# A change to a kernel

A Trainium2 kernel in raw Bass. Each change is traced through the code before it is run; then its result is given, and at the end why.

## The inputs

From the reference program:

~~~python
kernel_name = 'mk_seq_postln_d1_jaxref_r8_0adee2'
~~~

The reference program's inputs, by name, type and shape:

~~~text
L0_attn_x: float32 [4, 1024, 128]
L0_attn_Wq: float32 [128, 128]
L0_attn_Wk: float32 [128, 128]
L0_attn_Wv: float32 [128, 128]
L0_attn_Wo: float32 [128, 128]
L0_attn_Wg1: float32 [128, 8]
L0_attn_Wg2: float32 [8, 128]
L0_attn_ln_w: float32 [128]
L0_attn_ln_b: float32 [128]
L0_ffn_gate_w: float32 [128, 8]
L0_ffn_Wg: float32 [8, 128, 352]
L0_ffn_Wu: float32 [8, 128, 352]
L0_ffn_Wd: float32 [8, 352, 128]
L0_ffn_Sg: float32 [128, 176]
L0_ffn_Su: float32 [128, 176]
L0_ffn_Sd: float32 [176, 128]
~~~

## The kernel

This version passes the check below. Parts that the changes do not touch are left out, as marked.

~~~python
import math
from contextlib import ExitStack
import numpy as np
import concourse.bass as bass
from concourse import mybir
TOKENS, CH, HEADS, HD = 4096, 128, 16, 8
P = 128
H = P // 2
TILES = TOKENS // P
SEQ = 1024
BATCH_TILES = SEQ // P
EPS = 1e-5
U = 4
EXPERTS, TOP, INNER, SHARED = 8, 2, 352, 176
IC = 3
SC = 2
SLOTS = 2 * P
REGION = TOKENS + SLOTS
SLOT_TILES = (TOP * TOKENS + EXPERTS * (SLOTS - 1)) // SLOTS
DUMMY = SLOT_TILES - TOP * TOKENS // SLOTS
ROW = 132
DEST, WEIGHT = 128, 129
# ... lines 23 to 30 stand in the diff
YROWS = TOP * TOKENS + (EXPERTS + DUMMY) * SLOTS
# ... lines 32 to 46 left out
             "countdown": np.tile(EXPERTS - np.arange(EXPERTS)[None, :], (P, 1)),
# ... lines 48 to 59 left out
    rows = np.zeros(((EXPERTS + DUMMY) * SLOTS, ROW), np.int32)
# ... lines 61 to 66 left out
_, CONST_AT = constants()
CONST_W = sum(w for _, w in CONST_AT.values())
def build(nc, x, xT, Wqkv, Wg1T, Wg2, Wo, ln, gate_w, Wg, Wu, Wd, Sgu, Sd, consts, halves, indices, pads, out):
    f32, f16, i32, u32 = mybir.dt.float32, mybir.dt.float16, mybir.dt.int32, mybir.dt.uint32
    ALU, ACT, AX = mybir.AluOpType, mybir.ActivationFunctionType, mybir.AxisListType
    ctx = ExitStack()
    with ctx:
        sb = lambda n, s, d=f32: ctx.enter_context(nc.sbuf_tensor(n, s, d))
        ps = lambda n, s, d=f32: ctx.enter_context(nc.psum_tensor(n, s, d))
        sem = lambda n: ctx.enter_context(nc.semaphore(n))
        const_sb = sb("const_sb", [P, CONST_W])
        C = lambda k: const_sb[:, CONST_AT[k][0]:CONST_AT[k][0] + CONST_AT[k][1]]
        half = sb("half", [P, 2 * P + EXPERTS], f16)
        earlier_tokens, all_ones, first_places = half[:, 0:P], half[:, P:2 * P], half[:, 2 * P:]
# ... lines 81 to 93 left out
        router_w_hi = sb("router_w_hi", [P, EXPERTS], f16)
        router_w_lo = sb("router_w_lo", [P, EXPERTS], f16)
        silu_warm = sb("silu_warm", [P, 1])
        x_sb = sb("x_sb", [P, TILES, P])
        x1_rows = sb("x1_rows", [P, TILES, TOP, ROW])
        x1T = sb("x1T", [P, 2, TOKENS], f16)
# ... lines 100 to 105 left out
        v_spread = sb("v_spread", [P, VR, 2, 8, 32])
        masked_energies = sb("masked_energies", [P, 2, 4, 256])
# ... lines 108 to 110 left out
        gated_out = sb("gated_out", [P, 2, P])
        squares_out = sb("squares_out", [P, P])
        stat = sb("stat", [P, 2, 3])
        var_eps = sb("var_eps", [P, 2])
        rstd = sb("rstd", [P, 2, 2])
        x1_shift = sb("x1_shift", [P, 2])
        x_plus = sb("x_plus", [P, 2, P])
# ... lines 118 to 123 left out
        chosen = sb("chosen", [P, 2, R + 1, EXPERTS], f16)
# ... lines 125 to 137 left out
        real_tiles = sb("real_tiles", [P, U], i32)
# ... lines 139 to 145 stand in the diff
        w_down = sb("w_down", [P, EXPERTS, IC * P])
        w_hi_flat, w_lo_flat = (w[:, :, :, :].rearrange("p e g n -> p (e g n)") for w in (w_hi, w_lo))
# ... lines 148 to 156 stand in the diff
        silu_gate = arena[:, n:n + 2 * IC * SLOTS].rearrange("p (a c n) -> p a c n", a=2, c=IC)
        n += 2 * IC * SLOTS
        hidden_T = arena[:, n:n + 2 * IC * SLOTS].rearrange("p (a c n) -> p a c n", a=2, c=IC)
        n += 2 * IC * SLOTS
# ... lines 161 to 168 stand in the diff
        final_parts = sb("final_parts", [P, TILES, 6])
# ... lines 170 to 173 left out
        rows = nc.dram_tensor("rows", [(EXPERTS + 1) * REGION, ROW], f32).ap()
        ydram = nc.dram_tensor("ydram", [YROWS, P], f32).ap()
        b_in = ps("b_in", [P, 512])
        b_turn = ps("b_turn", [P, 512])
        b_es = ps("b_es", [P, 4, 512])
# ... lines 179 to 182 left out
        gate_ps = b_turn[:, 2 * P:3 * P]
# ... lines 184 to 193 stand in the diff
        sum_banks = [None] * SUMS_ON_DVE + [b_in[:, :], b_es[:, 3, :], b_turn[:, :], b_o[:, :], b_es[:, 0, :]]
        up_banks = [(b_es[:, 0, :], b_es[:, 1, :], b_es[:, 2, :]), (b_es[:, 3, :], b_turn[:, :], b_o[:, :])]
# ... lines 196 to 202 stand in the diff
        setup_dve = sem("setup_dve")
        setup_pool = sem("setup_pool")
        shared_w_padded = sem("shared_w_padded")
        weights_padded = sem("weights_padded")
# ... lines 207 to 210 left out
        v_done = sem("v_done")
# ... lines 212 to 218 left out
        products_masked = sem("products_masked")
        state_added = sem("state_added")
# ... lines 221 to 226 stand in the diff
        x_biased = sem("x_biased")
        x_summed = sem("x_summed")
# ... lines 229 to 231 left out
        x1_done = sem("x1_done")
        x1T_hi_done = sem("x1T_hi_done")
        x1T_lo_done = sem("x1T_lo_done")
        logits_read = sem("logits_read")
        marks_summed = sem("marks_summed")
        countdown_set = sem("countdown_set")
        route_step = sem("route_step")
        choice_marked = sem("choice_marked")
# ... lines 240 to 242 left out
        rank_read = sem("rank_read")
        placed = sem("placed")
        destinations_set = sem("destinations_set")
        table_step = sem("table_step")
        table_made = sem("table_made")
        table_loaded = sem("table_loaded")
        fill_rows_stored = sem("fill_rows_stored")
        dummy_rows_stored = sem("dummy_rows_stored")
        shared_gate_done = sem("shared_gate_done")
        shared_up_done = sem("shared_up_done")
        shared_silu_done = sem("shared_silu_done")
        shared_hidden_done = sem("shared_hidden_done")
        shared_y_done = sem("shared_y_done")
# ... lines 256 to 277 left out
        masked = [sem(f"masked{r}") for r in range(2)]
        slots_loaded = [sem(f"slots_loaded{k}") for k in range(U)]
        rows_scattered = [sem(f"rows_scattered{k}") for k in range(R)]
        yscaled = [sem(f"yscaled{k}") for k in range(U)]
# ... lines 282 to 301 stand in the diff
            for i in range(peel):
# ... lines 303 to 315 left out
        def _(sp):
# ... lines 317 to 323 left out
            for b in range(4):
                sp.dma_start(x_sb[:, 8 * b:8 * b + 8, :], x[SEQ * b:SEQ * (b + 1), :].rearrange("(t p) c -> p t c", p=P)).then_inc(x_loaded, 16)
            sp.dma_start(rows[EXPERTS * REGION:EXPERTS * REGION + DUMMY * SLOTS, :], pads[EXPERTS * SLOTS:, :]).then_inc(dummy_rows_stored, 16)
# ... lines 327 to 343 stand in the diff
                if t % 2 == 0:
                    load_ffn(t // 2 - XR // 2)
            sp.wait_ge(table_made, 1)
# ... lines 347 to 354 stand in the diff
            sp.wait_ge(fill_rows_stored, 16 * EXPERTS)
# ... lines 356 to 387 left out
        def _(pe):
# ... lines 389 to 410 left out
                nc.tensor.transpose(b_turn[:, 0:P], roped[:, t % KR, P:2 * P], C("identity"))
                nc.tensor.transpose(b_turn[:, P:2 * P], roped[:, t % KR, 0:P], C("identity")).then_inc(turned, 1)
# ... lines 413 to 434 left out
            def attend(t):
# ... lines 436 to 447 left out
                for j in range(2):
                    for c in range(2):
                        for g in range(4):
                            scores = masked_energies[:, t % 2, g, P * c + H * j:P * c + H * j + H]
# ... lines 452 to 457 stand in the diff
                    return
                if tile(s - 3):
                    pe.wait_ge(x_summed, s - 2)
# ... lines 461 to 464 left out
                if quad_ranked(s - 1) is not None:
                    pe.wait_ge(rank_read, quad_ranked(s - 1) + 1)
                last = None
# ... lines 468 to 496 stand in the diff
                if tile(s - 2):
# ... lines 498 to 519 stand in the diff
                    pe.wait_ge(gate_tanh_done, TILES); pe.wait_ge(turns_copied, TILES)
                if q == 1:
                    pe.wait_ge(gated, TILES)
                pe.wait_ge(shared_hidden_done, 2 * q + 2)
                if q >= 2:
# ... lines 525 to 532 stand in the diff
            nc.tensor.matmul(b_p[:, 0:P], C("center"), wo_scaled[:, :], start=True, stop=True)
# ... lines 534 to 539 left out
            for s in range(LAST_STEP + 1):
                bank_p(s)
                proj(s + 3)
                attend(s - 1)
# ... lines 544 to 557 stand in the diff
# ... lines 558 to 561 left out
                for b in range(2):
                    mm = nc.tensor.transpose(slots_T_ps[:, b * P:(b + 1) * P], slot_rows[:, k, b, 0:P], C("identity"))
# ... lines 564 to 613 left out
                nc.tensor.matmul(sum_banks[q], C("identity"), group(x_sb, q), start=True, stop=False, skip_group_check=True)
            for q in range(SUMS_ON_DVE, FINALS):
                pe.wait_ge(results_loaded[q], 32)
                nc.tensor.matmul(sum_banks[q], C("identity"), group(y0, q), start=False, stop=False, skip_group_check=True)
                nc.tensor.matmul(sum_banks[q], C("identity"), group(y1, q), start=False, stop=True, skip_group_check=True).then_inc(results_summed, 1)
        @block.scalar
        def _(act):
# ... lines 621 to 644 left out
            def turns_copy(t):
# ... lines 646 to 653 left out
                if tile(t - GR):
                    act.wait_ge(gated, t - GR + 1)
                nc.scalar.activation(gate_tanh[:, t % GR, :], gate_ps, ACT.Tanh, scale=0.5).then_inc(gate_tanh_done, 1)
# ... lines 657 to 663 stand in the diff
                if tile(t - 1):
# ... lines 665 to 671 stand in the diff
                act.wait_ge(x1_shift_done, t + 1)
                both = x_plus[:, t % 2, :].unsqueeze(1).broadcast_to([P, TOP, P])
                nc.scalar.activation(x1_rows[:, t, :, 0:P], both, ACT.Identity, scale=rstd[:, 1 - t % 2, 1:2], bias=x1_shift[:, t % 2:t % 2 + 1]).then_inc(x1_done, 1)
            def weigh(g):
                act.wait_ge(gap_done, g + 1)
                nc.scalar.activation(gap_tanh[:, :], gap[:, g % 2, :], ACT.Tanh, scale=0.5).then_inc(gap_tanh_done, 1)
                act.wait_ge(gap_tanh_done, g + 1)
                for c in range(TOP):
                    ins = nc.scalar.activation(x1_rows[:, R * g:R * g + R, c, WEIGHT:WEIGHT + 1], gap_tanh[:, :].unsqueeze(2), ACT.Copy,
                                               scale=(0.5, -0.5)[c], bias=0.5)
# ... lines 682 to 699 stand in the diff
            nc.scalar.activation(w_gate[:, :], b_p[:, P:2 * P], ACT.Copy).then_inc(setup_act, 1)
            nc.scalar.activation(rhs2[:, P:], b_p[:, 0:P], ACT.Copy, scale=math.sqrt(CH)).then_inc(setup_act, 1)
# ... lines 702 to 705 left out
            for s in range(LAST_STEP + 1):
# ... lines 707 to 713 left out
                normalise(s - 3)
# ... lines 715 to 726 stand in the diff
# ... lines 727 to 762 left out
        def _(dve):
# ... lines 764 to 783 left out
            def mask(t, r):
                if not tile(t):
                    return
                dve.wait_ge(products_done if r else energies_done, t + 1)
                if tile(t - 2):
                    dve.wait_ge(attended, t - 1)
                tri = C("tri").unsqueeze(1).unsqueeze(1).broadcast_to([P, 2, 4, H])
                nc.vector.tensor_tensor(masked_energies[:, t % 2, 2 * r:2 * r + 2, :].rearrange("p c (b n) -> p c b n", n=H),
                                        b_es[:, 2 * r:2 * r + 2, 0:256].rearrange("p c (b n) -> p c b n", n=H), tri, ALU.mult).then_inc(masked[r], 1)
            def mask_products(t):
                if not tile(t):
                    return
                dve.wait_ge(products_done, t + 1)
                if tile(t - 2):
                    dve.wait_ge(attended, t - 1); dve.wait_ge(state_added, t - 1 - (t - 1) // BATCH_TILES)
                nc.vector.tensor_tensor(products[:, t % 2, :, :], products_ps.rearrange("p (a n) -> p a n", a=2),
                                        C("own").unsqueeze(1).broadcast_to([P, 2, P]), ALU.mult).then_inc(products_masked, 1)
            def gate(t):
                if not tile(t):
                    return
                dve.wait_ge(attended, t + 1); dve.wait_ge(gate_tanh_done, t + 1)
                if tile(t - 2):
                    dve.wait_ge(bank_p_written, t - 1)
                nc.vector.scalar_tensor_tensor(out=gated_out[:, t % 2, :], in0=gate_tanh[:, t % GR, :], scalar=1.0, in1=outT,
                                               op0=ALU.add, op1=ALU.mult).then_inc(gated, 1)
            def add_x(t):
                if not tile(t):
                    return
                if t % R == 0:
                    dve.wait_ge(x_biased, t // R + 1)
# ... lines 814 to 820 stand in the diff
                    return
                dve.wait_ge(powers_done, t + 2); dve.wait_ge(x1_moments, t + 1)
                nc.vector.scalar_tensor_tensor(out=x1_shift[:, t % 2:t % 2 + 1], in0=stat[:, 1 - t % 2, 1:2], scalar=-1.0, in1=rstd[:, 1 - t % 2, 1:2],
                                               op0=ALU.mult, op1=ALU.mult).then_inc(x1_shift_done, 1)
            def x_stats(t):
                if not tile(t):
                    return
                dve.wait_ge(x_summed, t + 1)
                nc.vector.bn_stats(moment_parts[:, t % 2, :], x_plus[:, t % 2, :]).then_inc(x1_stats, 1)
            def x_moments(t):
                if not tile(t):
                    return
                dve.wait_ge(x1_stats, t + 1)
                nc.vector.bn_aggr(stat[:, 1 - t % 2, 1:3], moment_parts[:, t % 2, :]).then_inc(x1_moments, 1)
            def x1T_lo(t):
# ... lines 836 to 852 stand in the diff
                route(nc.vector.tensor_reduce(top_score[:, :], is_top[:, :, :], AX.X, ALU.max))
                route(nc.vector.tensor_tensor(one_hot[:, g % 2, 0, :, :], countdown, wide(top_score[:, :]), ALU.is_equal))
                nc.vector.scalar_tensor_tensor(out=rest_logits[:, :, :], in0=one_hot[:, g % 2, 0, :, :], scalar=FAR_BELOW, in1=logits,
# ... lines 856 to 861 stand in the diff
                route(nc.vector.tensor_reduce(top_score[:, :], is_top[:, :, :], AX.X, ALU.max))
                route(nc.vector.tensor_tensor(one_hot[:, g % 2, 1, :, :], countdown, wide(top_score[:, :]), ALU.is_equal))
            def mark(g):
# ... lines 865 to 868 left out
                if g < QUADS - 1:
                    dve.wait_ge(choice_marked, g + 1)
# ... lines 871 to 877 stand in the diff
                dve.wait_ge(rank_read, g + 1)
                with nc.allow_low_precision("whole numbers below 2^24, exact in either type"):
                    nc.vector.tensor_reduce(place[:, g, :, :], picked_places[:, :, :, :], AX.X, ALU.add).then_inc(placed, 1)
            def shared_add(q):
# ... lines 882 to 896 stand in the diff
                    nc.vector.tensor_tensor(shared_lo[:, :, 0:SHARED], shared_staged[:, :, :], shared_hi[:, :, 0:SHARED], ALU.subtract).then_inc(weights_lo_done, 1)
# ... lines 898 to 911 stand in the diff
                chain(nc.vector.tensor_copy(tile_sums[0][:, :], tiles_int[:, :]))
                for n in range(3):
                    d = 1 << n
# ... lines 915 to 920 stand in the diff
                chain(nc.vector.tensor_reduce(entry[:, 1:2], ended_tiles[:, :], AX.X, ALU.add))
# ... lines 922 to 927 left out
                chain(nc.vector.tensor_scalar(real_tiles[:, :], C("countdown")[:, EXPERTS - U:], tile_sums[3][:, EXPERTS - 1:], -1.0, ALU.add, ALU.add))
# ... lines 929 to 933 left out
            nc.vector.tensor_copy(countdown_ps, C("countdown")).then_inc(countdown_set, 1)
# ... lines 935 to 939 left out
            nc.vector.memset(w_lo_rows[:, :, INNER:], 0.0).then_inc(weights_padded, 1)
            nc.vector.memset(shared_hi[:, :, SHARED:], 0.0).then_inc(weights_padded, 1)
# ... lines 942 to 953 stand in the diff
                x_stats(s - 2)
# ... lines 955 to 964 left out
                x1T_lo(s - 4)
# ... lines 966 to 983 stand in the diff
# ... lines 984 to 1033 left out
            final_scale(FINALS - 1)
# ... lines 1035 to 1041 stand in the diff
            nc.gpsimd.memset(x1_rows[:, :, :, P:], 0.0).then_inc(setup_pool, 1)
# ... lines 1043 to 1078 left out
            def scatter(t, c):
                if t % R == 0 and c == 0:
                    pool.wait_ge(placed, t // R + 1); pool.wait_ge(weighed, t // R + 1); pool.wait_ge(destinations_set, 1)
                nc.gpsimd.indirect_dma_start(out=rows, out_offset=bass.IndirectOffsetOnAxis(ap=place[:, t // R, c, t % R:t % R + 1], axis=0),
                                             in_=x1_rows[:, t, c, :], in_offset=None).then_inc(rows_scattered[t % R], 16)
# ... lines 1084 to 1091 left out
            for s in range(LAST_STEP + 1):
# ... lines 1093 to 1100 left out
                if s < QUADS:
# ... lines 1102 to 1108 stand in the diff
                for b in range(2):
# ... lines 1110 to 1135 left out
        Sgu=_np.stack([f("Sg"), f("Su")], 1), Sd=f("Sd"),
# ... lines 1137 to 1147 left out
~~~

## The check

Each version is built for the chip and then run in the instruction-level simulator with its race detector on. The run must end, and the outputs must be finite and agree with the reference within bounds. A version can fail by a data race, a semaphore race, a deadlock, NaN or inf, wrong values, a read of memory that it has not written, or a refusal by the build. The simulator fills memory that was never written with NaN and refuses most reads of bytes that still belong to an earlier tile.

## Change 1, to the kernel above

~~~diff
--- before.py
+++ after.py
@@ -23,8 +23,7 @@
 R = 4
 QUADS = TILES // R
 XR, KR, TR, VR, GR, SR = 4, 4, 3, 5, 3, 3
-LAST_STEP = TILES + 5
-SPLIT_FROM = 10
+LAST_STEP = TILES
 FINALS, FT = 8, TILES // 8
 SUMS_ON_DVE = 3
 FINALS_ON_DVE = (5,)
@@ -139,7 +138,7 @@
         real_scatters = sb("real_scatters", [P, U], i32)
         tile_entries = sb("tile_entries", [P, 2], i32)
         tile_list = sb("tile_list", [1, 2 * P], i32)
-        FFN_LOADS = 16 * (3 + 2 + IC)
+        DOWN_LOADS = 16 * (3 + IC)
         ffn_staged = sb("ffn_staged", [P, EXPERTS, 2, INNER])
         w_hi = sb("w_hi", [P, EXPERTS, 2, IC * P], f16)
         w_lo = sb("w_lo", [P, EXPERTS, 2, IC * P], f16)
@@ -148,9 +147,9 @@
         w_hi_rows, w_lo_rows = (w[:, :, :, :].rearrange("p e g n -> p (e g) n") for w in (w_hi, w_lo))
         w_down_flat = w_down[:, :, :].rearrange("p e n -> p (e n)")
         shared_staged = sb("shared_staged", [P, 2, SHARED])
-        shared_hi = sb("shared_hi", [P, 2, SC * P], f16)
-        shared_lo = sb("shared_lo", [P, 2, SC * P], f16)
-        shared_w_down = sb("shared_w_down", [P, SC, P])
+        shared_hi = sb("shared_hi", [P, 2, P + H], f16)
+        shared_lo = sb("shared_lo", [P, 2, P + H], f16)
+        shared_w_down = sb("shared_w_down", [P, 1 + 2, P])
         arena = ffn_staged[:, :, :, :].rearrange("p e g n -> p (e g n)")
         slot_rows = arena[:, 0:U * 2 * ROW].rearrange("p (a b n) -> p a b n", a=U, b=2)
         n = U * 2 * ROW
@@ -161,8 +160,9 @@
         scaled_y = arena[:, n:n + U * 2 * P].rearrange("p (a b n) -> p a b n", a=U, b=2)
         slots_T = sb("slots_T", [P, 2, 2, SLOTS], f16)
         slot_meta = sb("slot_meta", [P, U, 2, 2])
-        shared_hidden_T = masked_energies[:, :, :, :].rearrange("p a b n -> p a (b n)").rearrange("p a (c n) -> p a c n", c=SC)
-        shared_silu_T = v_spread[:, 0:4, :, :, :].rearrange("p a c i n -> p (a c i n)").rearrange("p (a c n) -> p a c n", a=2, c=SC)
+        shared_hidden = masked_energies[:, :, :, :].rearrange("p a b n -> p a (b n)")
+        shared_silu = v_spread[:, 0:4, :, :, :].rearrange("p a c i n -> p (a c i n)").rearrange("p (a n) -> p a n", a=2)
+        first_rows, last_rows = slice(0, 512), slice(512, 768)
         x1_flat = x1_rows[:, :, :, :].rearrange("p t c n -> p (t c n)")
         y0 = x1_flat[:, 0:TILES * P].rearrange("p (t c) -> p t c", c=P)
         y1 = x1_flat[:, TILES * P:2 * TILES * P].rearrange("p (t c) -> p t c", c=P)
@@ -184,10 +184,14 @@
         projected_out = b_p[:, 0:2 * P]
         x1T_ps = b_p[:, 2 * P:3 * P]
         logits_ps = b_p[:, 3 * P:3 * P + R * EXPERTS]
+        last_projected_out = b_in[:, 0:2 * P]
+        last_logits_ps = b_in[:, 2 * P:2 * P + R * EXPERTS]
+        last_x1T_ps = b_es[:, 3, 0:P]
         rank_ps = b_p[:, 3 * P + R * EXPERTS:3 * P + 2 * R * EXPERTS]
         ends_ps = b_p[:, 3 * P + 2 * R * EXPERTS:3 * P + (2 * R + 1) * EXPERTS]
         countdown_ps = b_p[:, 3 * P + (2 * R + 1) * EXPERTS:3 * P + (2 * R + 2) * EXPERTS]
-        shared_up_banks = [b_es[:, n, :] for n in range(4)]
+        shared_gate_ps = [b_es[:, 0, :], b_es[:, 2, 0:256]]
+        shared_up_ps = [b_es[:, 1, :], b_es[:, 2, 256:512]]
         shared_y = [b_turn[:, :], b_o[:, :]]
         slots_T_ps = b_in[:, 0:SLOTS]
         y_ps = b_p[:, 0:SLOTS]
@@ -196,7 +200,8 @@
         weights_loaded = sem("weights_loaded")
         x_loaded = sem("x_loaded")
         indices_loaded = sem("indices_loaded")
-        ffn_loaded = sem("ffn_loaded")
+        up_loaded = sem("up_loaded")
+        down_loaded = sem("down_loaded")
         warm_zeroed = sem("warm_zeroed")
         setup_act = sem("setup_act")
         setup_products = sem("setup_products")
@@ -221,6 +226,10 @@
         attended = sem("attended")
         gated = sem("gated")
         bank_p_written = sem("bank_p_written")
+        last_projected = sem("last_projected")
+        last_turned = sem("last_turned")
+        last_logits = sem("last_logits")
+        last_ranked = sem("last_ranked")
         squares_summed = sem("squares_summed")
         var_eps_done = sem("var_eps_done")
         powers_done = sem("powers_done")
@@ -282,20 +291,19 @@
         y_scattered = [sem(f"y_scattered{k}") for k in range(U)]
         results_loaded = [sem(f"results_loaded{k}") for k in range(FINALS)]
         block = ctx.enter_context(nc.Block())
-        up_at = {TILES: 0, TILES + 1: 1, TILES + 3: 2, TILES + 5: 3}
-        down_at = {TILES + 2: 0, TILES + 4: 1}
-        UPS_IN_STEPS, DOWNS_IN_STEPS = len(up_at), len(down_at)
+        high_halves_at = {3 + n: n - 1 for n in range(5)} | {10 + 4 * n: 4 + n for n in range(4)}
+        low_halves_at = {4 + n: n - 1 for n in range(5)}
         def tile(t):
             return 0 <= t < TILES
         def quad_routed(s):
             t = s - 5
             return t // R if tile(t) and t % R == R - 1 else None
         def rank_step(g):
-            return R * g + R - 1 + 5 + (2 if g < QUADS - 1 else 1)
+            return R * g + R - 1 + 5 + 2
         def quad_ranked(s):
             return next((g for g in range(QUADS) if rank_step(g) == s), None)
         def quad_second(s):
-            return quad_routed(s - 1) if quad_routed(s - 1) != QUADS - 1 and quad_routed(s) != QUADS - 1 else quad_routed(s)
+            return quad_routed(s - 1)
         def summed(q, n):
             return x_sb[:, FT * q + n, :] if q < SUMS_ON_DVE else sum_banks[q][:, n * P:(n + 1) * P]
         def slot_steps(eng, body, n, after, peel):
@@ -327,17 +335,18 @@
             w_down_chunks = w_down[:, :, :].rearrange("p e (c h) -> p e c h", c=IC)
             def load_ffn(part):
                 if part == 0:
-                    sp.dma_start(shared_staged[:, :, :], Sgu).then_inc(ffn_loaded, 16)
-                    sp.dma_start(ffn_staged[:, :, 0, :], Wg.rearrange("e h i -> h e i")).then_inc(ffn_loaded, 16)
+                    sp.dma_start(shared_staged[:, :, :], Sgu).then_inc(up_loaded, 16)
+                    sp.dma_start(ffn_staged[:, :, 0, :], Wg.rearrange("e h i -> h e i")).then_inc(up_loaded, 16)
+                    sp.dma_start(ffn_staged[:, :, 1, :], Wu.rearrange("e h i -> h e i")).then_inc(up_loaded, 16)
                 if part == 1:
-                    sp.dma_start(ffn_staged[:, :, 1, :], Wu.rearrange("e h i -> h e i")).then_inc(ffn_loaded, 16)
-                    sp.dma_start(shared_w_down[:, 0, :], Sd[0:P, :]).then_inc(ffn_loaded, 16)
+                    sp.dma_start(shared_w_down[:, 0, :], Sd[0:P, :]).then_inc(down_loaded, 16)
                     sp.wait_ge(shared_w_padded, 1)
-                    sp.dma_start(shared_w_down[0:SHARED - P, 1, :], Sd[P:SHARED, :]).then_inc(ffn_loaded, 16)
+                    for h in range(2):
+                        sp.dma_start(shared_w_down[H * h:H * h + SHARED - P, 1 + h, :], Sd[P:SHARED, :]).then_inc(down_loaded, 16)
                 if part == 2:
                     for c in range(IC):
                         n = min(P, INNER - c * P)
-                        sp.dma_start(w_down_chunks[0:n, :, c, :], Wd[:, c * P:c * P + n, :].rearrange("e i h -> i e h")).then_inc(ffn_loaded, 16)
+                        sp.dma_start(w_down_chunks[0:n, :, c, :], Wd[:, c * P:c * P + n, :].rearrange("e i h -> i e h")).then_inc(down_loaded, 16)
             for t in range(XR, TILES):
                 sp.wait_ge(turned, t - XR + 1)
                 sp.dma_start(xT_ring[:, t % XR, :], xT[:, t * P:(t + 1) * P]).then_inc(xT_loaded[t % XR], 16)
@@ -347,8 +356,9 @@
             for e in range(EXPERTS):
                 end = sp.value_load(ends[0:1, e:e + 1], min_val=0, max_val=EXPERTS * REGION)
                 sp.dma_start(rows[bass.ds(end, SLOTS), :], pads[e * SLOTS:(e + 1) * SLOTS, :]).then_inc(fill_rows_stored, 16)
-            sp.wait_ge(table_made, 2)
-            sp.dma_start(tile_list[0:1, :], tile_entries[:, :]).then_inc(table_loaded, 16)
+                if e == EXPERTS // 2 - 1:
+                    sp.wait_ge(table_made, 2)
+                    sp.dma_start(tile_list[0:1, :], tile_entries[:, :]).then_inc(table_loaded, 16)
             sp.wait_ge(table_loaded, 16)
             for k in range(R):
                 sp.wait_ge(rows_scattered[k], 32 * QUADS)
@@ -452,6 +462,29 @@
                             mm = nc.tensor.matmul(outT[32 * g:32 * g + 32, H * c:H * c + H], v_spread[:, t % VR, c, 2 * g + j, :], scores,
                                                   start=False, stop=(j == 1), tile_position=(0, 32 * g), skip_group_check=True)
                 mm.then_inc(attended, 1)
+            def logits_of(t):
+                o = (last_logits_ps if t >= TILES - R else logits_ps)[:, (t % R) * EXPERTS:(t % R + 1) * EXPERTS]
+                xh, xl = x1T[:, 0, t * P:(t + 1) * P], x1T[:, 1, t * P:(t + 1) * P]
+                nc.tensor.matmul(o, xh, router_w_hi[:, :], start=True, stop=False)
+                nc.tensor.matmul(o, xl, router_w_hi[:, :], start=False, stop=False)
+                return nc.tensor.matmul(o, xh, router_w_lo[:, :], start=False, stop=True)
+            def rank_of(g):
+                pe.wait_ge(choice_marked, g + 1)
+                if g:
+                    pe.wait_ge(marks_summed, g)
+                marks = chosen[:, g % 2, 0:R, :].rearrange("p t e -> p (t e)")
+                earlier_marks = chosen[:, g % 2, R:, :].broadcast_to([P, R, EXPERTS])
+                nc.tensor.matmul(rank_ps, earlier_tokens, marks, start=True, stop=True)
+                for d in range(1, R):
+                    nc.tensor.matmul(rank_ps[:, d * EXPERTS:], all_ones, marks[:, 0:(R - d) * EXPERTS], start=False, stop=True, skip_group_check=True)
+                ranks = rank_ps.rearrange("p (t e) -> p t e", e=EXPERTS)
+                nc.tensor.matmul(ranks, all_ones, first_places.unsqueeze(1).broadcast_to([P, R, EXPERTS]), start=False, stop=True, skip_group_check=True)
+                last = nc.tensor.matmul(ranks, all_ones, earlier_marks, start=False, stop=True, skip_group_check=True)
+                if g == QUADS - 1:
+                    for t in range(R + 1):
+                        nc.tensor.matmul(ends_ps, all_ones, chosen[:, g % 2, t, :], start=(t == 0), stop=False)
+                    last = nc.tensor.matmul(ends_ps, all_ones, first_places, start=False, stop=True)
+                return last
             def bank_p(s):
                 routed = quad_routed(s - 1)
                 if not (tile(s - 2) or tile(s - 5) or quad_ranked(s) is not None):
@@ -468,29 +501,9 @@
                 if s == 5:
                     pe.wait_ge(setup_dve, 6)
                 if tile(s - 5):
-                    t = s - 5
-                    o = logits_ps[:, (t % R) * EXPERTS:(t % R + 1) * EXPERTS]
-                    xh, xl = x1T[:, 0, t * P:(t + 1) * P], x1T[:, 1, t * P:(t + 1) * P]
-                    nc.tensor.matmul(o, xh, router_w_hi[:, :], start=True, stop=False)
-                    nc.tensor.matmul(o, xl, router_w_hi[:, :], start=False, stop=False)
-                    last = nc.tensor.matmul(o, xh, router_w_lo[:, :], start=False, stop=True)
-                ranked = quad_ranked(s)
-                if ranked is not None:
-                    pe.wait_ge(choice_marked, ranked + 1)
-                    if ranked:
-                        pe.wait_ge(marks_summed, ranked)
-                    marks = chosen[:, ranked % 2, 0:R, :].rearrange("p t e -> p (t e)")
-                    earlier_marks = chosen[:, ranked % 2, R:, :].broadcast_to([P, R, EXPERTS])
-                    nc.tensor.matmul(rank_ps, earlier_tokens, marks, start=True, stop=True)
-                    for d in range(1, R):
-                        nc.tensor.matmul(rank_ps[:, d * EXPERTS:], all_ones, marks[:, 0:(R - d) * EXPERTS], start=False, stop=True, skip_group_check=True)
-                    ranks = rank_ps.rearrange("p (t e) -> p t e", e=EXPERTS)
-                    nc.tensor.matmul(ranks, all_ones, first_places.unsqueeze(1).broadcast_to([P, R, EXPERTS]), start=False, stop=True, skip_group_check=True)
-                    last = nc.tensor.matmul(ranks, all_ones, earlier_marks, start=False, stop=True, skip_group_check=True)
-                    if ranked == QUADS - 1:
-                        for t in range(R + 1):
-                            nc.tensor.matmul(ends_ps, all_ones, chosen[:, ranked % 2, t, :], start=(t == 0), stop=False)
-                        last = nc.tensor.matmul(ends_ps, all_ones, first_places, start=False, stop=True)
+                    last = logits_of(s - 5)
+                if quad_ranked(s) is not None:
+                    last = rank_of(quad_ranked(s))
                 if tile(s - 4):
                     pe.wait_ge(x1_done, s - 3)
                     last = nc.tensor.transpose(x1T_ps, x1_rows[:, s - 4, 0, 0:P], C("identity"))
@@ -498,22 +511,37 @@
                     pe.wait_ge(gated, s - 1)
                     last = nc.tensor.matmul(projected_out, gated_out[:, s % 2, :], rhs2[:, :], start=True, stop=True)
                 last.then_inc(bank_p_written, 1)
-            def shared_up(q):
-                if q == 0:
+            def project_last():
+                pe.wait_ge(v_done, TILES); pe.wait_ge(gated, TILES)
+                nc.tensor.matmul(last_projected_out, gated_out[:, (TILES - 1) % 2, :], rhs2[:, :], start=True, stop=True).then_inc(last_projected, 1)
+            def turn_last(t):
+                pe.wait_ge(products_masked, TILES); pe.wait_ge(x1_done, t + 1)
+                pe.wait_ge(x1T_hi_done, t); pe.wait_ge(x1T_lo_done, t)
+                nc.tensor.transpose(last_x1T_ps, x1_rows[:, t, 0, 0:P], C("identity")).then_inc(last_turned, 1)
+            def logits_last(t):
+                pe.wait_ge(x1T_hi_done, t + 1); pe.wait_ge(x1T_lo_done, t + 1)
+                if t == TILES - R:
+                    pe.wait_ge(x_summed, TILES); pe.wait_ge(squares_summed, TILES)
+                logits_of(t).then_inc(last_logits, 1)
+            def shared_up(q, c):
+                if q == 0 and c == 0:
                     pe.wait_ge(weights_hi_done, 1); pe.wait_ge(weights_lo_done, 1)
-                    pe.wait_ge(weights_padded, 4); pe.wait_ge(ffn_loaded, FFN_LOADS)
-                    pe.wait_ge(masked[0], TILES); pe.wait_ge(masked[1], TILES); pe.wait_ge(products_masked, TILES)
-                pe.wait_ge(x1T_lo_done, R * q + R); pe.wait_ge(x1T_hi_done, R * q + R)
-                for c in range(SC):
-                    if q:
-                        pe.wait_ge(shared_hidden_done, 2 * q - 1 + c)
-                    for gu in range(2):
-                        bank = shared_up_banks[2 * gu + c]
-                        w, wlo = shared_hi[:, gu, c * P:(c + 1) * P], shared_lo[:, gu, c * P:(c + 1) * P]
-                        xh, xl = x1T[:, 0, q * 512:(q + 1) * 512], x1T[:, 1, q * 512:(q + 1) * 512]
-                        nc.tensor.matmul(bank, w, xh, start=True, stop=False)
-                        nc.tensor.matmul(bank, w, xl, start=False, stop=False)
-                        nc.tensor.matmul(bank, wlo, xh, start=False, stop=True).then_inc(shared_up_done if gu else shared_gate_done, 1)
+                    pe.wait_ge(weights_padded, 4); pe.wait_ge(down_loaded, DOWN_LOADS)
+                    pe.wait_ge(masked[0], TILES); pe.wait_ge(masked[1], TILES)
+                if c == 0:
+                    pe.wait_ge(x1T_lo_done, R * q + R); pe.wait_ge(x1T_hi_done, R * q + R)
+                if q:
+                    pe.wait_ge(shared_hidden_done, 2 * q - 1 + c)
+                for gu, ps_of in enumerate((shared_gate_ps, shared_up_ps)):
+                    for n, (w, part) in enumerate(((shared_hi, 0), (shared_hi, 1), (shared_lo, 0))):
+                        if c == 0:
+                            mm = nc.tensor.matmul(ps_of[0], w[:, gu, 0:P], x1T[:, part, q * 512:(q + 1) * 512], start=(n == 0), stop=(n == 2))
+                        else:
+                            for h in range(2):
+                                mm = nc.tensor.matmul(ps_of[1][H * h:H * h + H, :], w[:, gu, P:], x1T[:, part, q * 512 + 256 * h:q * 512 + 256 * h + 256],
+                                                      start=(n == 0), stop=(n == 2), tile_position=(0, H * h), skip_group_check=True)
+                    if c == 0 or gu:
+                        mm.then_inc(shared_up_done if gu else shared_gate_done, 1)
             def shared_down(q):
                 k = q % 2
                 if q == 0:
@@ -525,8 +553,8 @@
                     pe.wait_ge(shared_added, q - 1)
                 for n in range(4):
                     o = shared_y[k][:, n * P:(n + 1) * P]
-                    nc.tensor.matmul(o, shared_hidden_T[:, k, 0, n * P:(n + 1) * P], shared_w_down[:, 0, :], start=True, stop=False)
-                    mm = nc.tensor.matmul(o, shared_hidden_T[:, k, 1, n * P:(n + 1) * P], shared_w_down[:, 1, :], start=False, stop=True)
+                    nc.tensor.matmul(o, shared_hidden[:, k, n * P:(n + 1) * P], shared_w_down[:, 0, :], start=True, stop=False)
+                    mm = nc.tensor.matmul(o, shared_hidden[:, k, 512 + (n % 2) * P:512 + (n % 2 + 1) * P], shared_w_down[:, 1 + n // 2, :], start=False, stop=True)
                 mm.then_inc(shared_y_done, 1)
             proj(0)
             pe.wait_ge(setup_dve, 3)
@@ -544,14 +572,30 @@
                 energies(s)
                 products_of(s)
                 turn(s + 1)
-                if s in up_at:
-                    shared_up(up_at[s])
-                if s in down_at:
-                    shared_down(down_at[s])
-            for q in range(DOWNS_IN_STEPS, QUADS - 1):
-                shared_down(q)
-                if q + 2 < QUADS:
-                    shared_up(q + 2)
+            shared_up(0, 0)
+            project_last()
+            turn_last(TILES - 3)
+            shared_up(0, 1)
+            shared_up(1, 0)
+            turn_last(TILES - 2)
+            logits_last(TILES - 4)
+            logits_last(TILES - 3)
+            pe.wait_ge(logits_read, QUADS - 1); pe.wait_ge(x1T_lo_done, TILES - 3)
+            rank_of(QUADS - 2).then_inc(last_ranked, 1)
+            shared_down(0)
+            turn_last(TILES - 1)
+            logits_last(TILES - 2)
+            shared_up(1, 1)
+            logits_last(TILES - 1)
+            shared_up(2, 0)
+            shared_down(1)
+            pe.wait_ge(rank_read, QUADS - 1)
+            rank_of(QUADS - 1).then_inc(last_ranked, 1)
+            shared_up(2, 1)
+            for q in range(3, QUADS):
+                shared_up(q, 0)
+                shared_down(q - 1)
+                shared_up(q, 1)
             def slot_turn(i, j, lag):
                 ok, t, k, r = stage(i, j, lag)
                 if not ok:
@@ -657,7 +701,7 @@
             def x1T_hi(t):
                 if not tile(t):
                     return
-                nc.scalar.activation(x1T[:, 0, t * P:(t + 1) * P], x1T_ps, ACT.Copy).then_inc(x1T_hi_done, 1)
+                nc.scalar.activation(x1T[:, 0, t * P:(t + 1) * P], last_x1T_ps if t > TILES - 4 else x1T_ps, ACT.Copy).then_inc(x1T_hi_done, 1)
             def squares(t):
                 if not tile(t):
                     return
@@ -665,7 +709,7 @@
                     act.wait_ge(squares_summed, t)
                 if tile(t - 2):
                     act.wait_ge(var_eps_done, t - 1)
-                nc.scalar.activation(squares_out[:, :], projected_out[:, 0:P], ACT.Square, accum_out=stat[:, t % 2, 0:1]).then_inc(squares_summed, 1)
+                nc.scalar.activation(squares_out[:, :], (last_projected_out if t == TILES - 1 else projected_out)[:, 0:P], ACT.Square, accum_out=stat[:, t % 2, 0:1]).then_inc(squares_summed, 1)
             def normalise(t):
                 if not tile(t):
                     return
@@ -682,18 +726,24 @@
                 ins.then_inc(weighed, 1)
             def split(e):
                 if e < 0:
-                    act.wait_ge(ffn_loaded, FFN_LOADS)
+                    act.wait_ge(up_loaded, 48)
                     nc.scalar.activation(shared_hi[:, :, 0:SHARED], shared_staged[:, :, :], ACT.Copy).then_inc(weights_hi_done, 1)
                 else:
                     nc.scalar.activation(w_hi[:, e, :, 0:INNER], ffn_staged[:, e, :, :], ACT.Copy).then_inc(weights_hi_done, 1)
-            def shared(q):
-                for c in range(SC):
-                    act.wait_ge(shared_gate_done, 2 * q + c + 1)
-                    if q >= 2:
-                        act.wait_ge(shared_hidden_done, 2 * (q - 2) + c + 1)
-                    elif q == 0 and c == 0:
-                        act.wait_ge(attended, TILES)
-                    nc.scalar.activation(shared_silu_T[:, q % 2, c, :], shared_up_banks[c], ACT.Silu).then_inc(shared_silu_done, 1)
+            def shared_gate(q, c):
+                if c == 0:
+                    act.wait_ge(shared_gate_done, q + 1)
+                else:
+                    act.wait_ge(shared_up_done, 2 * q + 2)
+                if q >= 2:
+                    act.wait_ge(shared_hidden_done, 2 * (q - 2) + c + 1)
+                elif q == 0 and c == 0:
+                    act.wait_ge(attended, TILES)
+                rows = last_rows if c else first_rows
+                nc.scalar.activation(shared_silu[:, q % 2, rows], shared_gate_ps[c], ACT.Silu).then_inc(shared_silu_done, 1)
+            def turned_last(t):
+                act.wait_ge(last_turned, t - (TILES - 4))
+                x1T_hi(t)
             act.wait_ge(setup_pool, 4)
             silu_qk(0); v_copy(0)
             act.wait_ge(setup_products, 1)
@@ -715,12 +765,26 @@
                 turns_copy(s + 1)
                 if quad_ranked(s + 1) is not None:
                     weigh(quad_ranked(s + 1))
-                if s >= SPLIT_FROM and (s - SPLIT_FROM) % 2 == 0 and (s - SPLIT_FROM) // 2 <= EXPERTS:
-                    split((s - SPLIT_FROM) // 2 - 1)
-                if s in up_at:
-                    shared(up_at[s])
-            for q in range(UPS_IN_STEPS, QUADS):
-                shared(q)
+                if s in high_halves_at:
+                    split(high_halves_at[s])
+            shared_gate(0, 0)
+            act.wait_ge(last_projected, 1)
+            squares(TILES - 1)
+            turned_last(TILES - 3)
+            normalise(TILES - 2)
+            shared_gate(0, 1)
+            weigh(QUADS - 2)
+            shared_gate(1, 0)
+            turned_last(TILES - 2)
+            normalise(TILES - 1)
+            turned_last(TILES - 1)
+            shared_gate(1, 1)
+            shared_gate(2, 0)
+            weigh(QUADS - 1)
+            shared_gate(2, 1)
+            for q in range(3, QUADS):
+                shared_gate(q, 0)
+                shared_gate(q, 1)
             def slots_hi(i, j, lag):
                 ok, t, k, r = stage(i, j, lag)
                 if not ok:
@@ -814,7 +878,7 @@
                 dve.wait_ge(powers_done, t + 1)
                 if tile(t - 2):
                     dve.wait_ge(x1_done, t - 1)
-                nc.vector.scalar_tensor_tensor(out=x_plus[:, t % 2, :], in0=projected_out[:, P:2 * P], scalar=rstd[:, t % 2, 0:1], in1=x_sb[:, t, :],
+                nc.vector.scalar_tensor_tensor(out=x_plus[:, t % 2, :], in0=(last_projected_out if t == TILES - 1 else projected_out)[:, P:2 * P], scalar=rstd[:, t % 2, 0:1], in1=x_sb[:, t, :],
                                                op0=ALU.mult, op1=ALU.add).then_inc(x_summed, 1)
             def x1_shifted(t):
                 if not tile(t):
@@ -836,17 +900,23 @@
                 if not tile(t):
                     return
                 dve.wait_ge(x1T_hi_done, t + 1)
-                nc.vector.tensor_tensor(x1T[:, 1, t * P:(t + 1) * P], x1T_ps, x1T[:, 0, t * P:(t + 1) * P], ALU.subtract).then_inc(x1T_lo_done, 1)
+                nc.vector.tensor_tensor(x1T[:, 1, t * P:(t + 1) * P], last_x1T_ps if t > TILES - 4 else x1T_ps, x1T[:, 0, t * P:(t + 1) * P], ALU.subtract).then_inc(x1T_lo_done, 1)
             link = [0]
             def route(ins):
                 link[0] += 1
                 ins.then_inc(route_step, 1)
                 dve.wait_ge(route_step, link[0])
             wide = lambda a: a.unsqueeze(2).broadcast_to([P, R, EXPERTS])
-            countdown = countdown_ps.unsqueeze(1).broadcast_to([P, R, EXPERTS])
-            logits = logits_ps.rearrange("p (t e) -> p t e", e=EXPERTS)
+            def countdown_of(g):
+                return (countdown_ps if g < QUADS - 2 else C("countdown")).unsqueeze(1).broadcast_to([P, R, EXPERTS])
             def choose_first(g):
-                dve.wait_ge(bank_p_written, R * g + R - 1 + 5 - 1)
+                last = g == QUADS - 1
+                if last:
+                    dve.wait_ge(last_logits, R)
+                else:
+                    dve.wait_ge(bank_p_written, R * g + R - 1 + 5 - 1)
+                logits = (last_logits_ps if last else logits_ps).rearrange("p (t e) -> p t e", e=EXPERTS)
+                countdown = countdown_of(g)
                 route(nc.vector.tensor_reduce(top_logits[:, 0, :], logits, AX.X, ALU.max))
                 route(nc.vector.tensor_tensor(is_top[:, :, :], logits, wide(top_logits[:, 0, :]), ALU.is_equal))
                 route(nc.vector.tensor_tensor(is_top[:, :, :], is_top[:, :, :], countdown, ALU.mult))
@@ -856,6 +926,7 @@
                                                op0=ALU.mult, op1=ALU.add).then_inc(logits_read, 1)
             def choose_second(g):
                 dve.wait_ge(logits_read, g + 1)
+                countdown = countdown_of(g)
                 route(nc.vector.tensor_reduce(top_logits[:, 1, :], rest_logits[:, :, :], AX.X, ALU.max))
                 route(nc.vector.tensor_tensor(is_top[:, :, :], rest_logits[:, :, :], wide(top_logits[:, 1, :]), ALU.is_equal))
                 route(nc.vector.tensor_tensor(is_top[:, :, :], is_top[:, :, :], countdown, ALU.mult))
@@ -871,7 +942,10 @@
                     with nc.allow_low_precision("whole numbers up to 32, exact in either type"):
                         nc.vector.tensor_reduce(chosen[:, 1 - g % 2, R, :], chosen[:, g % 2, :, :].rearrange("p t e -> p e t"), AX.X, ALU.add).then_inc(marks_summed, 1)
             def locate(g):
-                dve.wait_ge(bank_p_written, rank_step(g) - 1)
+                if g < QUADS - 2:
+                    dve.wait_ge(bank_p_written, rank_step(g) - 1)
+                else:
+                    dve.wait_ge(last_ranked, g - (QUADS - 3))
                 nc.vector.tensor_tensor(picked_places[:, :, :, :], one_hot[:, g % 2, :, :, :],
                                         rank_ps.rearrange("p (t e) -> p t e", e=EXPERTS).unsqueeze(1).broadcast_to([P, TOP, R, EXPERTS]),
                                         ALU.mult).then_inc(rank_read, 1)
@@ -882,15 +956,14 @@
                 dve.wait_ge(shared_y_done, q + 1); dve.wait_ge(x1_done, R * q + R)
                 nc.vector.tensor_tensor(x_sb[:, R * q:R * q + R, :], shared_y[q % 2].rearrange("p (t c) -> p t c", t=R), x1_rows[:, R * q:R * q + R, 0, 0:P],
                                         ALU.add).then_inc(shared_added, 1)
-            def shared_hidden(q):
-                if q == 0:
+            def hide(q, c):
+                if q == 0 and c == 0:
                     dve.wait_ge(attended, TILES)
-                for c in range(SC):
-                    dve.wait_ge(shared_up_done, 2 * q + c + 1); dve.wait_ge(shared_silu_done, 2 * q + c + 1)
-                    if q >= 2 and c == 0:
-                        dve.wait_ge(shared_y_done, q - 1)
-                    nc.vector.tensor_tensor(shared_hidden_T[:, q % 2, c, :], shared_silu_T[:, q % 2, c, :],
-                                            shared_up_banks[2 + c], ALU.mult).then_inc(shared_hidden_done, 1)
+                dve.wait_ge(shared_up_done, 2 * q + c + 1); dve.wait_ge(shared_silu_done, 2 * q + c + 1)
+                if q >= 2 and c == 0:
+                    dve.wait_ge(shared_y_done, q - 1)
+                rows = last_rows if c else first_rows
+                nc.vector.tensor_tensor(shared_hidden[:, q % 2, rows], shared_silu[:, q % 2, rows], shared_up_ps[c], ALU.mult).then_inc(shared_hidden_done, 1)
             def split_lo(e):
                 dve.wait_ge(weights_hi_done, e + 2)
                 if e < 0:
@@ -898,14 +971,14 @@
                 else:
                     nc.vector.tensor_tensor(w_lo[:, e, :, 0:INNER], ffn_staged[:, e, :, :], w_hi[:, e, :, 0:INNER], ALU.subtract).then_inc(weights_lo_done, 1)
             table_link = [0]
-            def table():
-                def chain(ins):
-                    table_link[0] += 1
-                    ins.then_inc(table_step, 1)
-                    dve.wait_ge(table_step, table_link[0])
-                dve.wait_ge(bank_p_written, LAST_STEP - 1)
+            def chain(ins):
+                table_link[0] += 1
+                ins.then_inc(table_step, 1)
+                dve.wait_ge(table_step, table_link[0])
+            def table_ends():
                 chain(nc.vector.tensor_copy(base[:, :], ends_ps))
                 nc.vector.tensor_copy(ends[:, :], base[:, :]).then_inc(table_made, 1)
+            def table_sums():
                 chain(nc.vector.tensor_tensor(pair_counts[:, :], base[:, :], C("first"), ALU.subtract))
                 chain(nc.vector.tensor_scalar(counts_up[:, :], pair_counts[:, :], float(SLOTS - 1), None, ALU.add))
                 chain(nc.vector.tensor_scalar(tiles_int[:, :], counts_up[:, :], SLOTS.bit_length() - 1, None, ALU.logical_shift_right))
@@ -915,6 +988,7 @@
                     nc.vector.tensor_copy(tile_sums[n + 1][:, 0:d], tile_sums[n][:, 0:d]).then_inc(table_step, 1)
                     table_link[0] += 1
                     chain(nc.vector.tensor_tensor(tile_sums[n + 1][:, d:], tile_sums[n][:, d:], tile_sums[n][:, 0:EXPERTS - d], ALU.add))
+            def table_rows():
                 chain(nc.vector.tensor_scalar(ended[:, :], tile_sums[3][:, :], C("row"), None, ALU.is_le))
                 chain(nc.vector.tensor_tensor(ended_tiles[:, :], ended[:, :], tile_sums[0][:, :], ALU.mult))
                 chain(nc.vector.tensor_reduce(entry[:, 0:1], ended[:, :], AX.X, ALU.add))
@@ -942,12 +1016,12 @@
             nc.vector.memset(shared_lo[:, :, SHARED:], 0.0).then_inc(weights_padded, 1)
             dve.wait_ge(indices_loaded, 16); dve.wait_ge(setup_pool, 4)
             nc.vector.tensor_copy(x1_rows[:, :, :, DEST:DEST + 1].bitcast(i32), destinations[:, :].rearrange("p (t c) -> p t c", c=TOP).unsqueeze(3)).then_inc(destinations_set, 1)
-            for s in range(LAST_STEP + 1):
+            for s in range(TILES):
                 for r in range(2):
                     mask(s - 1, r)
                 mask_products(s - 1)
-                if s >= TILES - 1:
-                    split_lo(s - TILES)
+                if s in low_halves_at:
+                    split_lo(low_halves_at[s])
                 rope_add(s + 2)
                 add_x(s - 2)
                 x1_shifted(s - 3)
@@ -966,18 +1040,51 @@
                 x_moments(s - 2)
                 gate(s - 1)
                 rope_cos(s + 3)
-                if s == LAST_STEP:
-                    table()
-                if s - 1 in down_at:
-                    shared_add(down_at[s - 1])
-                if s in up_at:
-                    shared_hidden(up_at[s])
-            for q in range(DOWNS_IN_STEPS, QUADS - 1):
-                shared_add(q)
-                if q + 2 < QUADS:
-                    shared_hidden(q + 2)
-                if q + 4 < EXPERTS:
-                    split_lo(q + 4)
+            for r in range(2):
+                mask(TILES - 1, r)
+            mask_products(TILES - 1)
+            dve.wait_ge(x1T_hi_done, TILES - 3); dve.wait_ge(squares_summed, TILES - 1)
+            choose_first(QUADS - 2)
+            gate(TILES - 1)
+            add_x(TILES - 2)
+            x_stats(TILES - 2)
+            x1_shifted(TILES - 3)
+            x_moments(TILES - 2)
+            x1T_lo(TILES - 4)
+            choose_second(QUADS - 2)
+            mark(QUADS - 2)
+            hide(0, 0)
+            add_x(TILES - 1)
+            x_stats(TILES - 1)
+            x1_shifted(TILES - 2)
+            x_moments(TILES - 1)
+            x1T_lo(TILES - 3)
+            hide(0, 1)
+            x1T_lo(TILES - 2)
+            x1_shifted(TILES - 1)
+            locate(QUADS - 2)
+            hide(1, 0)
+            x1T_lo(TILES - 1)
+            choose_first(QUADS - 1)
+            hide(1, 1)
+            choose_second(QUADS - 1)
+            mark(QUADS - 1)
+            shared_add(0)
+            locate(QUADS - 1)
+            table_ends()
+            hide(2, 0)
+            hide(2, 1)
+            shared_add(1)
+            table_sums()
+            hide(3, 0)
+            hide(3, 1)
+            table_rows()
+            shared_add(2)
+            for q in range(4, QUADS):
+                hide(q, 0)
+                split_lo(q)
+                hide(q, 1)
+                shared_add(q - 1)
             def evac(i, j, lag):
                 ok, t, k, r = stage(i, j, lag)
                 if not ok:
@@ -1035,7 +1142,7 @@
         @block.gpsimd
         def _(pool):
             nc.gpsimd.memset(silu_warm[:, :], 0.0).then_inc(warm_zeroed, 1)
-            nc.gpsimd.memset(shared_w_down[:, 1, :], 0.0).then_inc(shared_w_padded, 1)
+            nc.gpsimd.memset(shared_w_down[:, 1:, :], 0.0).then_inc(shared_w_padded, 1)
             nc.gpsimd.memset(v_spread[:, :, :, :, :], 0.0).then_inc(setup_pool, 1)
             nc.gpsimd.memset(v_rows[:, :, 1, :], 0.0).then_inc(setup_pool, 1)
             nc.gpsimd.memset(stat[:, :, :], 1.0).then_inc(setup_pool, 1)
@@ -1102,7 +1209,11 @@
                     bias(s)
                 if quad_ranked(s) is not None:
                     ready += range(R * quad_ranked(s), R * quad_ranked(s) + R)
-            for t in ready:
+            powers(TILES + 1)
+            scatter(TILES - 10, 0)
+            powers(TILES + 2)
+            scatter(TILES - 10, 1)
+            for t in range(TILES - 9, TILES):
                 scatter(t, 0); scatter(t, 1)
             def scatter_results(j, n):
                 pool.wait_ge(table_made, 1); pool.wait_ge(yscaled[j], n)
~~~

### Trace

1. Hunks in order.
- Constants: LAST_STEP 37→32; SPLIT_FROM goes.
- Buffers: shared_hi/lo 256→192 columns; shared_w_down 2→3 chunks; shared_hidden and shared_silu views with rows 0:512 and 512:768.
- PSUM: last_projected_out and last_logits_ps in b_in, last_x1T_ps in b_es bank 3; shared gate/up in b_es 0, 1 and halves of 2.
- Semaphores: up_loaded/down_loaded; last_projected, last_turned, last_logits, last_ranked.
- Schedules: high/low halves, rank_step, quad_second.
- SP: load split; tile_list sent mid-fill.
- PE: logits_of, rank_of, the *_last functions, shared_up(q, c), shared_down, tail.
- ACT, DVE: last-tile PSUM choice, tails, table in three parts.
- Pool: wider memset, tail with powers and scatters.

2. Loads. up_loaded gets Sgu, Wg, Wu: 48, which `act.wait_ge(up_loaded, 48)` asks. down_loaded gets 1 + 2 + 3 DMAs = 96 = 16 * (3 + IC). Does ACT at s=3 (split(-1)) stall SP? Part 0 is issued at t=4, after `turned` ≥ 1, which PE reaches before ACT's step 3. Closed. Low halves run at DVE s=4..8 for -1..3, behind weights_hi_done, then q=4..7: nine in all.

3. Bytes: hi and lo lose 2·64·2 = 256 each; shared_w_down gains 512. Net zero.

4. Second chunk layout. Weight columns 128..191 give M=64, written at partitions 64h with tile_position (0, 64h), tokens 256h..256h+255. shared_down takes columns 512+(n%2)·128 with w_down chunk 1+n//2; chunk 1+h holds Sd rows at partitions 64h..64h+47, zeros elsewhere by `memset(shared_w_down[:, 1:, :], 0.0)`, and the DMAs wait shared_w_padded. h = n//2, so tokens agree. Columns 176..191 are padded to zero before weights_padded reaches 4.

Can the start flags in bank 2 damage anything? The Trainium skill's PSUM page says first_mm clears bits, not data, over bank × written quadrants. h=0 and h=1 own different quadrants, and gate ends before up starts. Closed.

5. Bank 2 readers: ACT reads gate c=1 only after `shared_up_done, 2 * q + 2`, so PE has finished both halves; DVE reads after shared_silu_done 2q+2. PE rewrites after shared_hidden_done 2q. No collision. Counts: shared_gate_done is q+1 after (q,0); shared_up_done 2q+c+1; all three engines go through (q,c) in one order.

6. Is products_masked missed by shared_up(0,0)? It writes banks 0 and 1. The line placing products_ps is left out; mask r=1 (banks 2, 3) waits products_done while r=0 waits only energies_done, which points to banks 2 or 3. Bank 2 is first written by shared_up(0,1), after turn_last(29), which has `pe.wait_ge(products_masked, TILES)`.

7. Tile coverage. PE bank_p(32) projects 30, transposes 28, scores 27, ranks nothing; rank_step is 4g+10, so g ≤ 5 is in the loop. The tail projects 31, turns 29..31, scores 28..31, ranks 6 and 7. `t > TILES - 4` selects 29..31. DVE's loop ends at s=31: add_x to 29, x1_shifted to 28, x1T_lo to 27, gate to 30, choose_first to quad 5 (s=28), locate 5 (s=30). Its tail adds add_x 30, 31; shifts 29..31; lo 28..31; quads 6, 7. ACT's tail has squares 31, normalise 30, 31, weigh 6, 7. All complete.

8. Deadlock at the first tail wait? DVE waits x1T_hi_done 29 and squares_summed 31 before x1_shifted(29). ACT step 32 ends with normalise(29), which needs that shift. Between normalise(s - 3) and turns_copy(s + 1) no line is omitted, so x1T_hi(28) and squares(30) sit before it, in the unseen lines. PE bank_p(32) needs x_summed 30, x1_done 29, gated 31: all from DVE/ACT step 31. choose_first(6) needs bank_p_written 31: bank_p(s) brings the count to s−1, so 31. Closed.

9. PE tail against the others.
- up(0,0): masked 32. project_last: gated 32, after choose_first(6).
- turn_last(29): x1_done 30, x1T_lo 29; both precede hide(0,0) on DVE.
- up(0,1), then up(1,0): hidden 1, given by hide(0,0), which needs up(0,0) and silu 1.
- turn_last(30): x1_done 31 ← x1_shifted(30) ← add_x(31) ← powers(33) ← squares(31) ← last_projected. Lo 30 ← x1T_lo(29).
- logits 28, 29; rank 6: choice_marked 7 already set before hide(0,0).
- shared_down(0): hidden 2; hide(0,1) needs silu 2, after normalise(30) on ACT.
- turn_last(31): x1_done 32 ← x1_shifted(31) ← powers(34), and x1T_lo(30) ← turned 2.
- logits 30, up(1,1), logits 31: x1T_lo 32 follows hide(1,0), needing up_done 3 and silu 3. Both come earlier.
- up(2,0): hidden 3. shared_down(1): hidden 4; hide(1,1) follows choose_first(7), with last_logits 4 issued already.
- rank 7: rank_read 7, choice_marked 8. No circle.

10. Middle and last shared trips. q=4: PE up(4,0) needs hidden 7, down(3) hidden 8 and shared_added 2; DVE hide(4,0) needs y 3, from down(2). Last: up(7,1) needs hidden 14 = hide(6,1). Downs 2..6 and adds to 6 match the old range; down(7) stood outside it before too.

11. Bank b_p in the tail. DVE reads logits 6, projected 30 and x1T 28 there; rank_of(6) waits logits_read 7 and x1T_lo_done 29, the last of those reads in DVE order, and ACT's reads precede. The countdown for quads 6, 7 comes from SBUF. locate(6) waits last_ranked 1; rank_of(7) waits rank_read 7; locate(7) waits 2, and table_ends follows.

12. Bank b_in: project_last waits v_done 32. ACT squares(31) and DVE add_x(31) are ordered through powers_done 32; logits_last(28) waits x_summed and squares_summed 32. Bank b_es 3: each turn waits hi and lo of the tile before; lo waits hi. No two engines meet.

13. Rings. add_x(31) overwrites x_plus[1] after x1_done 30; x1_shift follows. powers(34) overwrites rstd[0] after x1_moments 32, behind that wait. Its body is left out but unchanged; powers_done 33 serves x1_shifted(31). chosen[1] for mark(7) was read by rank 5, before locate(5).

14. Pool: quads 0..5 make tiles 0..23 ready. One pop a step over s=11..32 would leave 22 and 23, as TILES - 10 = 22 assumes; the popping lines are left out. Quad waits stand at t=24 and 28.

15. Table: chain carries one counter through the three parts, each ending in a waited link. SP waits table_made 2 after four fills; table_rows does not wait on SP. gap_done's producer is left out; mark(g) on DVE has room for it.

16. No fault appears. The riskiest access is bank 2 under the second shared chunk, closed by turn_last(29)'s products_masked wait; next the DVE wait on x1T_hi_done, closed by the adjacency of normalise and turns_copy. The forecast is a pass, with the unseen Pool and gap lines as residue.

Verdict before the run: it passes the check (chance of passing: 82 in 100).

### Result

The version passed the check. It also gave the right result on a Trainium2 chip.

## Why change 1 passed

A near version deadlocked:

~~~text
DeadlockException: Deadlock detected!
simulate(): machine quiescent with 11 timeline(s) still parked — deadlock:
  Core 0: ACT waits for PE, PE waits for ACT.
  The program has branches, so an instruction said to be still to come may never run.
  Core 0: ACT is stuck at I-5725 (Activation, kernel.py:740): shared_gate_done (Sem160) is 2 and must be >= 3. PE I-2935 (Matmult, kernel.py:538) would add 1, but comes 25 instructions after I-2905, where PE is stuck; 5 more instructions would add to it.
[cut]
~~~

From that version to this one:

~~~diff
--- before.py
+++ after.py
@@ -732,5 +732,8 @@
                     nc.scalar.activation(w_hi[:, e, :, 0:INNER], ffn_staged[:, e, :, :], ACT.Copy).then_inc(weights_hi_done, 1)
             def shared_gate(q, c):
-                act.wait_ge(shared_gate_done, 2 * q + c + 1)
+                if c == 0:
+                    act.wait_ge(shared_gate_done, q + 1)
+                else:
+                    act.wait_ge(shared_up_done, 2 * q + 2)
                 if q >= 2:
                     act.wait_ge(shared_hidden_done, 2 * (q - 2) + c + 1)
~~~

The easiest place to break was the ACT wait before each shared Silu. In `shared_up`, `if c == 0 or gu:` lets the gate product increment `shared_gate_done` only for c = 0, so the semaphore grows by one per q and ends at 8. The wait must follow that count. `shared_gate` does: `act.wait_ge(shared_gate_done, q + 1)` for c = 0, and `act.wait_ge(shared_up_done, 2 * q + 2)` for c = 1. The second also keeps ACT's read of bank 2 behind PE's up products in that bank.

The near version waited for `2 * q + c + 1`. `shared_gate(0, 0)` got 1, `shared_gate(0, 1)` got 2 from `shared_up(1, 0)`, and `shared_gate(1, 0)` asked for 3. The message agrees: "shared_gate_done (Sem160) is 2 and must be >= 3". The third increment is `shared_up(2, 0)`, and "5 more" are q = 3 to 7. PE was likely parked in `turn_last(TILES - 1)`, whose `x1_done` comes from `normalise(TILES - 1)`, which ACT issues after `shared_gate(1, 0)`: a circle. The rule, that a wait must match the increments reachable before it, comes from the code and the message.

The trace in hindsight. Step 5 decided it: it counted `shared_gate_done` as q+1 after (q,0) and `shared_up_done` as 2q+c+1, and matched ACT's waits. Step 9 then followed the tail that the near version broke, through `turn_last(31)` and its `x1_done` 32, and found no circle. One detail is false: step 15 says that each table part ends in a waited link, but `table_ends` ends in the copy to `ends` and `table_rows` in the instruction that writes `real_scatters`, and each of these only increments `table_made`. This does no harm, since `table_sums` starts from `base`, whose link is waited, and no later DVE instruction reads `real_scatters`. Step 6 inferred the bank of `products_ps` from waits, and steps 13, 14 and 15 rested in part on left-out lines (`powers`, the Pool popping lines, the `gap_done` producer). The pass settles those doubts for the simulator, and the chip also gave the right result.

To carry over. When increments are dropped from some iterations of a producer, recount each consumer's wait from the increments that remain, and check that the producer reaches that count without needing the consumer's later work.
